# A change to a kernel

A Trainium2 kernel in raw Bass. Each change is traced through the code before it is run; then its result is given, and at the end why.

## The inputs

From the reference program:

~~~python
kernel_name = 'mk_macaron_d4_jaxref_r8_1ab274'
~~~

The reference program's inputs, by name, type and shape:

~~~text
L0_attn_x: float32 [1, 2048, 128]
L0_attn_w_qkv: float32 [128, 384]
L0_attn_w_out: float32 [128, 128]
L0_attn_pos_bias: float32 [44, 16]
L0_attn_scale_embed: float32 [44, 8]
L0_attn_if_gain: float32 [16]
L0_ffn_w_gate: float32 [352, 128]
L0_ffn_w_up: float32 [352, 128]
L0_ffn_w_down: float32 [128, 352]
L1_attn_wq: float32 [128, 128]
L1_attn_bq: float32 [128]
L1_attn_wk: float32 [128, 128]
L1_attn_bk: float32 [128]
L1_attn_wv: float32 [128, 128]
L1_attn_bv: float32 [128]
L1_attn_wo: float32 [128, 128]
L1_attn_bo: float32 [128]
L1_ffn_wqkv: float32 [2, 128, 1536]
L1_ffn_q_scale: float32 [2, 64]
L1_ffn_k_scale: float32 [2, 64]
L1_ffn_wo: float32 [2, 512, 128]
L1_ffn_ln_g: float32 [2, 128]
L1_ffn_ln_b: float32 [2, 128]
L1_ffn_w1: float32 [2, 128, 682]
L1_ffn_b1: float32 [2, 682]
L1_ffn_w2: float32 [2, 341, 128]
L1_ffn_b2: float32 [2, 128]
L2_attn_Wq: float32 [128, 128]
L2_attn_bq: float32 [128]
L2_attn_Wk: float32 [128, 128]
L2_attn_bk: float32 [128]
L2_attn_Wv: float32 [128, 128]
L2_attn_bv: float32 [128]
L2_attn_Wo: float32 [128, 128]
L2_attn_bo: float32 [128]
L2_ffn_w_router: float32 [8, 128]
L2_ffn_w1: float32 [128, 2048]
L2_ffn_w2: float32 [2048, 128]
L3_attn_Wq: float32 [128, 128]
L3_attn_bq: float32 [128]
L3_attn_Wk: float32 [128, 128]
L3_attn_bk: float32 [128]
L3_attn_Wv: float32 [128, 128]
L3_attn_bv: float32 [128]
L3_attn_Wp: float32 [128, 128]
L3_attn_bp: float32 [128]
L3_attn_rel_bias_table: float32 [32, 16]
L3_ffn_Wr: float32 [128, 8]
L3_ffn_br: float32 [8]
L3_ffn_W1: float32 [8, 128, 512]
L3_ffn_b1: float32 [8, 512]
L3_ffn_W2: float32 [8, 512, 128]
L3_ffn_b2: float32 [8, 128]
~~~

## The kernel

This version passes the check below. Parts that the changes do not touch are left out, as marked.

~~~python
from contextlib import ExitStack
import numpy as np
import concourse.bass as bass
from concourse import mybir
ALU = mybir.AluOpType
ACT = mybir.ActivationFunctionType
AXX = mybir.AxisListType.X
F32 = mybir.dt.float32
BF16 = mybir.dt.bfloat16
I32 = mybir.dt.int32
N = 2048
NT = 16
# ... lines 13 to 18 left out
ONES = float(np.frombuffer(np.array([0x3F803F80], np.uint32).tobytes(), np.float32)[0])
def const_arrays():
    f = np.float32
    c = {}
    ident = np.eye(128, dtype=f)
# ... lines 24 to 66 left out
    neg = np.zeros((16, 2, 384), f)
# ... lines 68 to 77 left out
class Queue:
    def __init__(self, sem):
        self.sem, self.count, self.items, self.waited = sem, 0, [], {}
    def wait(self, *tokens):
        for t in tokens:
            if not t:
                continue
            if isinstance(t, list):
                self.wait(*t)
            elif self.waited.get(t[0].num, 0) < t[1]:
                self.waited[t[0].num] = t[1]
                self.items.append(lambda e, t=t: e.wait_ge(t[0], t[1]))
    def do(self, fn, *tokens):
        self.wait(*tokens)
        self.count += 1
        self.items.append(lambda e: fn(e).then_inc(self.sem, 1))
        return (self.sem, self.count)
    def now(self):
        return (self.sem, self.count) if self.count else None
    def tt(self, o, a, b, op, *w):
        return self.do(lambda e: e.tensor_tensor(o, a, b, op), *w)
    def ts(self, o, a, s1, s2, op0, op1, *w):
# ... lines 100 to 104 left out
    def red(self, o, a, op, *w, neg=None, mag=None):
        return self.do(lambda e: e.tensor_reduce(o, a, AXX, op, negate=neg, apply_absolute_value=mag), *w)
    def copy(self, o, a, *w):
        return self.do(lambda e: e.tensor_copy(o, a), *w)
    def act(self, o, a, f, *w, bias=0.0, scale=1.0, acc=None):
        return self.do(lambda e: e.activation(o, a, f, bias=bias, scale=scale, accum_out=acc), *w)
    def fill(self, o, v, *w):
        return self.do(lambda e: e.memset(o, v), *w)
    def recip(self, o, a, *w):
        return self.do(lambda e: e.reciprocal(o, a), *w)
    def mm(self, parts, *w):
        def fn(e):
            for o, l, r, a, z in parts:
                last = e.matmul(o, l, r, start=a, stop=z, skip_group_check=True)
            return last
        return self.do(fn, *w)
    def tr(self, parts, ident, *w):
        def fn(e):
            for o, a in parts:
                k = a.shape[0]
                last = e.transpose(o, a, ident[0:k, 0:k])
            return last
        return self.do(fn, *w)
class DmaSem:
    def __init__(self, sem):
        self.sem, self.count = sem, 0
    def load(self, q, o, a, *w):
        q.wait(*w)
        self.count += 16
        q.items.append(lambda e: e.dma_start(o, a).then_inc(self.sem, 16))
        return (self.sem, self.count)
class Arena:
    def __init__(self, t, size):
        self.t, self.size, self.at = t, size, 0
# ... lines 139 to 157 left out
def bc(a, shape, *at):
    for x in at:
        a = a.unsqueeze(x)
    return a.broadcast_to(list(shape))
class Prog:
    pass
def build(nc, I, out, scr):
    ctx = ExitStack()
    with ctx:
        def sb(name, n):
            return ctx.enter_context(nc.sbuf_tensor(name, [128, n], F32))
        def sem(name):
            return ctx.enter_context(nc.semaphore(name))
        g = Prog()
        g.I, g.scr = I, scr
        g.X = shaped(sb("X", 2048)[:, :], (NT, 128))
        g.XN = shaped(sb("XN", 2048)[:, :], (NT, 128))
        g.XT = sb("XT", 2052)
        g.C = sb("C", 128 * 4 + 16 + 128)
        g.identb = ctx.enter_context(nc.sbuf_tensor("identb", [128, 128], BF16))
        g.st = shaped(sb("st", 96)[:, :], (NT, 6))
        g.mv = shaped(sb("mv", 32)[:, :], (NT, 2))
# ... lines 180 to 182 left out
        g.ar = Arena(sb("AR", 41500), 41500)
        ps = ctx.enter_context(nc.psum_tensor("ps", [128, 4096], F32))
        g.ps = ps
        g.bank = [ps[:, 512 * b:512 * b + 512] for b in range(8)]
        g.free = [None] * 8
        g.early = {}
        V, A, G, P, S = (Queue(sem(n)) for n in ("s_dve", "s_act", "s_pool", "s_pe", "s_sp"))
        g.V, g.A, g.G, g.P, g.S = V, A, G, P, S
# ... lines 191 to 193 left out
        g.d_st = [DmaSem(sem("d_st%d" % i)) for i in range(2)]
        g.d_ms = [DmaSem(sem("d_ms%d" % i)) for i in range(4)]
# ... lines 196 to 199 left out
        g.ident, g.anti, g.shift, g.carry = (g.C[:, 128 * i:128 * i + 128] for i in range(4))
# ... lines 201 to 205 left out
        stages = [l0_ffn, l0_attn, l0_ffn, l1_ffn, l1_attn, l1_ffn,
# ... lines 207 to 212 left out
        S.wait(t, *[(d.sem, d.count) for d in [g.d_scr] + g.d_ps])
        block = ctx.enter_context(nc.Block())
        @block.vector
        def _(e):
# ... lines 217 to 219 left out
        def _(e):
# ... lines 221 to 223 left out
        def _(e):
# ... lines 225 to 227 left out
        def _(e):
# ... lines 229 to 231 left out
        def _(e):
# ... lines 233 to 235 left out
def barrier(g):
    tokens = [q.now() for q in (g.V, g.A, g.G, g.P)]
    for q in (g.V, g.A, g.G, g.P, g.S):
        q.wait(*tokens)
    g.free = [None] * 8
def statistics(g, src, c, *w):
    V, G = g.V, g.G
    ts = [V.do(lambda e, k=k: e.bn_stats(g.st[:, 4 * c + k, :], src[k]), *w) for k in range(4)]
# ... lines 244 to 266 left out
def turn(g, src, dst, ready, scale=None, bias=None, shifted=False, banks=(0, 1)):
    A, V, P = g.A, g.V, g.P
# ... lines 269 to 286 left out
def quant(g, dst, src, ng, m, *w):
    V, G = g.V, g.G
# ... lines 289 to 293 left out
    ts = V.ts(s, s, 1.0 / 6.0, 1e-12, ALU.mult, ALU.max, t)
# ... lines 295 to 303 left out
def l0_ffn(g):
    V, A, G, P, S = g.V, g.A, g.G, g.P, g.S
# ... lines 306 to 308 left out
        g.wr.at = 0
# ... lines 310 to 337 left out
    for c in range(4):
        x4 = g.XN[:, 4 * c:4 * c + 4, :].rearrange("p a (b k) -> p (a b) k", k=16)
        mm = [z[:, 0:32] for z in m[0]]
# ... lines 341 to 362 left out
    def down(c):
# ... lines 364 to 370 left out
        te = [g.free[6], g.free[7]]
        parts = []
# ... lines 373 to 379 left out
    def add(c):
        t = ty[c]
        xs = g.X[:, 4 * c:4 * c + 4, :].rearrange("p a b -> p (a b)")
# ... lines 383 to 391 left out
def l0_attn(g):
    V, A, G, P, S = g.V, g.A, g.G, g.P, g.S
    ar = g.ar
    I = g.I
# ... lines 396 to 438 left out
        for k, dst, o in ((0, QT, 0), (1, KT, PAD), (2, VT, PAD)):
# ... lines 440 to 445 left out
    g.free[2] = g.free[3] = [g.free[2], g.free[3]]
# ... lines 447 to 450 left out
    def score_steps(c):
# ... lines 452 to 459 left out
        def gather(j, first, last):
            gr, b = j // 8, j // 8 % 2
# ... lines 462 to 470 left out
        for gr in range(6):
# ... lines 472 to 480 left out
    def soft_steps(c):
        flat = "p a b -> p (a b)"
# ... lines 483 to 528 left out
    def value_steps(c):
        pair = {}
# ... lines 531 to 547 left out
        def close():
# ... lines 549 to 554 left out
            xs = g.X[:, 4 * c:4 * c + 4, :].rearrange("p a b -> p (a b)")
# ... lines 556 to 569 left out
def weave(*lists):
    order = sorted((a + (b - a) * (i + 0.5) / len(x), k, i) for k, (x, a, b) in enumerate(lists) for i in range(len(x)))
    for _, k, i in order:
        lists[k][0][i]()
def l1_ffn(g):
    V, A, G, P, S = g.V, g.A, g.G, g.P, g.S
    ar = g.ar
    I = g.I
# ... lines 578 to 583 left out
    XF = g.XN
    tx = tn
    for l in range(2):
        ar.at = mark
        g.wr.at = 0
# ... lines 589 to 606 left out
        rq = ar.f32(NT, 256)
        trot = [g.d_ms[c].load(S, rq[:, 4 * c:4 * c + 4, :],
# ... lines 609 to 612 left out
        SQ = ar.f32(1024)
# ... lines 614 to 619 left out
        PB = ar.f32(3, 8, 192)
        PT = ar.f32(8, 128)
        PTP = ar.f32(8, 128, parts=64)
        OT = ar.f32(2, 4, 128)
# ... lines 624 to 627 left out
        tz = [V.fill(g.XT[64:128, 0:1], 0.0), G.fill(KTA[:, :, 0:64], 0.0), G.fill(VP[:, 7, :], 0.0)]
        tT = turn(g, XF, g.XT, tx, shifted=True)
# ... lines 630 to 636 left out
        last = {"t2": None, "sq": None, "s": None}
        qkr, tkt, tqt, trn, te, tp, tv, tpt, tot, tnb, tpr, trq, txo = ({} for _ in range(13))
        h2free, gsfree, htfree = [None] * 2, [None] * 2, [None] * 2
        th2, txt, tht, tb2, txc, txn = ({} for _ in range(6))
        def scale_rotation(i):
            r4 = rq[:, i, :].rearrange("p (a b) -> p a b", a=4)
            trq[i] = G.tt(r4, r4, QS, ALU.mult, trot[i // 4], tw)
        def proj(i, j):
            b = bank()
            t = P.mm([(g.bank[b], g.XT[:, 128 * i:128 * i + 128], WQ[:, 512 * j:512 * j + 512], True, True)],
                     g.free[b], tT[i // 4], tT[max(0, i * 128 - 1) // 512], tz, tw)
            if j < 2:
                sq = A.act(SQ[:, 512 * j:512 * j + 512], g.bank[b], ACT.Square, t, last["sq"])
                tpr[i, j] = b, t, sq
            else:
                tv1 = A.act(VS[:, i % 7, :], g.bank[b], ACT.Copy, t, vfree[i % 7])
                tv2 = V.copy(VP[:, i % 8, :], g.bank[b][64:128, :], tv1, vpfree[i % 8], tz)
# ... lines 654 to 660 left out
        def rotate(i):
# ... lines 662 to 664 left out
            for j in range(2):
                b, t, sq = tpr[i, j]
                src = g.bank[b].rearrange("p (h d) -> p h d", h=8)
                o1 = QK[:, q2, 512 * j:512 * j + 512].rearrange("p (h d) -> p h d", h=8)
                o2 = T2[:, 512 * j:512 * j + 512].rearrange("p (h d) -> p h d", h=8)
                V.tt(o1, src, bc(r4[:, 2 * j, :], [128, 8, 64], 1), ALU.mult, t, sq, trq[i], qkfree[q2])
                V.tt(o2[:, :, 0:32], src[:, :, 32:64], bc(r4[:, 2 * j + 1, 0:32], [128, 8, 32], 1), ALU.mult, last["t2"])
                t = V.tt(o2[:, :, 32:64], src[:, :, 0:32], bc(r4[:, 2 * j + 1, 32:64], [128, 8, 32], 1), ALU.mult)
                g.free[b] = [t, sq]
                ta.append(t)
            tr = V.red(rn[:, r, :], SQ.rearrange("p (a b) -> p a b", b=64), ALU.add, tpr[i, 0][2], tpr[i, 1][2],
                       rnfree[r])
            last["sq"] = tr
            t1 = G.tt(QK[:, q2, :], QK[:, q2, :], T2, ALU.add, ta)
            last["t2"] = t1
            t = G.tt(rn[:, r, :], rn[:, r, :], g.half[:, :], ALU.pow, tr)
            t = G.ts(rn[:, r, :], rn[:, r, :], 1e12, None, ALU.min, None, t)
            ko = QK[:, q2, 512:1024].rearrange("p (h d) -> p h d", h=8)
            t2 = G.tt(ko, ko, bc(rn[:, r, 8:16], [128, 8, 64], 2), ALU.mult, t, t1)
            trn[i] = G.ts(rn[:, r, 0:8], rn[:, r, 0:8], 8.0, None, ALU.mult, None, t)
            qkr[i] = [t1, t2]
        def turn_q(i):
            b = bank()
            t = P.tr([(g.bank[b][:, 128 * k:128 * k + 128], QK[:, i % 3, 128 * k:128 * k + 128]) for k in range(4)],
                     g.ident, g.free[b], qkr[i])
            qkfree[i % 3] = t
            g.free[b] = tqt[i] = A.act(QT[:, i % 2, :, :].rearrange("p a b -> p (a b)"), g.bank[b], ACT.Copy, t,
                                       qtfree[i % 2])
        def turn_k(i):
            b = bank()
            t = P.tr([(g.bank[b][:, 128 * k:128 * k + 128], QK[:, i % 3, 512 + 128 * k:640 + 128 * k]) for k in range(4)],
                     g.ident, g.free[b], qkr[i])
            qkfree[i % 3] = t
            g.free[b] = tkt[i] = A.act(KTA[:, :, 64 + 128 * i:192 + 128 * i],
                                       g.bank[b].rearrange("p (a b) -> p a b", a=4), ACT.Copy, t)
        def place():
            return {h: g.bank[2 * (h % 2) + h // 4][:, 192 * (h // 2 % 2):192 * (h // 2 % 2) + 192] for h in range(8)}
        def scores(i):
            where = place()
            bnd = bc(band[:, 1 if i == 0 else 0, :], [128, 2, 192], 1)
            parts = [(g.bank[b][:, 0:384].rearrange("p (s k) -> p s k", s=2), g.identb[:, :], bnd, True, False)
                     for b in range(4)]
            for h in range(8):
                p = 64 * (h % 2)
                parts.append((where[h], QT[p:p + 64, i % 2, h // 2, :],
                              KTA[p:p + 64, h // 2, 128 * i:128 * i + 192], False, True))
            t = P.mm(parts, tqt[i], tkt[i], tkt.get(i - 1), last["s"], tband)
            qtfree[i % 2] = t
            v = g.ps[:, 0:2048].rearrange("p (a b) -> p a b", a=4)[:, :, 0:384].rearrange("p a (s k) -> p a s k", s=2)
            nv = nb[:, i % 2, :].rearrange("p (a s o) -> p o a s", a=2, s=2)
            for o in range(2):
                t = V.red(nv[:, o], v[:, 2 * o:2 * o + 2], ALU.max, t, nbfree[i % 2], neg=True)
            t = V.tt(nb[:, i % 2, :], nb[:, i % 2, :], rn[:, i % 4, 0:8], ALU.mult, t, trn[i])
            tnb[i] = t
        def exps(i, heads):
            where = place()
            for h in heads:
                te[i] = A.act(PB[:, i % 3, h, :], where[h], ACT.Exp,
                              tnb[i], pbfree[i % 3], scale=rn[:, i % 4, h:h + 1], bias=nb[:, i % 2, h:h + 1],
                              acc=rs[:, i % 3, h:h + 1])
            last["s"] = nbfree[i % 2] = rnfree[i % 4] = te[i]
        def exps0(i):
            exps(i, (0, 1, 2))
        def exps1(i):
            exps(i, (3, 4, 5))
        def exps2(i):
            exps(i, (6, 7))
        def divide(i):
            t = V.recip(rs[:, i % 3, :], rs[:, i % 3, :], te[i])
            tp[i] = V.tt(PB[:, i % 3, :, :], PB[:, i % 3, :, :], bc(rs[:, i % 3, :], [128, 8, 192], 2), ALU.mult, t)
        def turn_weights(i, k):
            b = bank()
            t = P.tr([(g.bank[b][:, 128 * h:128 * h + 128], PB[:, i % 3, 4 * k + h, 64:192]) for h in range(4)],
                     g.ident, g.free[b], tp[i])
            g.free[b] = A.act(PT[:, 4 * k:4 * k + 4, :].rearrange("p a b -> p (a b)"), g.bank[b],
                              ACT.Copy, t, ptfree[0])
            tpt.setdefault(i, []).append(g.free[b])
            b = bank()
            t = P.tr([(g.bank[b][0:64, 128 * h:128 * h + 128], PB[:, i % 3, 4 * k + h, 0:64]) for h in range(4)],
                     g.ident, g.free[b])
            g.free[b] = V.copy(PTP[:, 4 * k:4 * k + 4, :].rearrange("p a b -> p (a b)"),
                               g.bank[b][0:64, :], t, ptfree[0])
            tpt[i].append(g.free[b])
# ... lines 748 to 752 left out
        def values(i):
# ... lines 754 to 756 left out
            for n in range(16):
                h = n // 4 * 2 + n % 2
                o = g.bank[b][64 * (h % 2):64 * (h % 2) + 64, 128 * (h // 2):128 * (h // 2) + 128]
                if n % 4 < 2:
                    parts.append((o, VS[:, i % 7, 64 * h:64 * h + 64], PT[:, h, :], True, False))
                else:
                    parts.append((o, VP[:, vp, 64 * h:64 * h + 64], PTP[:, h, :], False, True))
            t = P.mm(parts, g.free[b], tpt[i], tv[i], tv.get(i - 1), tz)
            ptfree[0] = vfree[i % 7] = vpfree[vp] = t
            g.free[b] = tot[i] = A.act(OT[:, i % 2, :, :].rearrange("p a b -> p (a b)"), g.bank[b], ACT.Copy, t,
                                       otfree[i % 2])
        def outward(i):
            b = bank()
            t = P.mm([(g.bank[b][:, 0:128], OT[:, i % 2, k, :], WO[:, k, :], k == 0, k == 3) for k in range(4)],
                     tot[i], g.free[b])
            otfree[i % 2] = t
            g.free[b] = txo[i] = V.tt(XF[:, i, :], g.bank[b][:, 0:128], XF[:, i, :], ALU.add, t, tT)
        def shift(c):
            own = XF[:, 4 * c:4 * c + 4, :]
            to = [txo[i] for i in range(4 * c, 4 * c + 4)]
            txc[c] = G.copy(XC[:, c, :], XF[:, 4 * c + 3, 64:128], to)
            t1 = G.copy(H2[:, c % 2, :, 0:64], own[:, :, 0:64], to, h2free[c % 2])
# ... lines 779 to 782 left out
            if c:
                parts.append((o[:, 0, :], g.carry, XC[:, c - 1, :], False, True))
            tm = P.mm(parts, to, g.free[b], txc.get(c - 1))
            g.free[b] = t = A.act(H2[:, c % 2, :, 64:128], o, ACT.Copy, tm, h2free[c % 2])
            tb2[c] = G.tt(own, own, bc(B2, [128, 4, 128], 1), ALU.add, tm, txc[c], t1, tw)
            four = [H2[:, c % 2, k, :] for k in range(4)]
            th2[c] = center(g, four, four, c, statistics(g, four, c, t, t1))
        def turn_h(c):
            b = bank()
            t = P.tr([(g.bank[b][:, 128 * k:128 * k + 128], H2[:, c % 2, k, :]) for k in range(4)], g.ident, th2[c],
                     g.free[b])
            h2free[c % 2] = t
            g.free[b] = txt[c] = A.act(g.XT[:, 512 * c:512 * c + 512], g.bank[b], ACT.Identity, t, scale=LG[:, 0:1],
                                       bias=LG[:, 1:2])
        def up(c):
            tht[c] = []
            rh = g.XT[:, 512 * c:512 * c + 512]
            for m in range(3):
                r, n = min(128, 341 - 128 * m), (3 * c + m) % 2
                b1, b0 = bank(), bank()
                t1 = P.mm([(g.bank[b1][0:r, :], W1[:, 341 + 128 * m:341 + 128 * m + r], rh, True, True)], txt[c],
                          g.free[b1])
                t0 = P.mm([(g.bank[b0][0:r, :], W1[:, 128 * m:128 * m + r], rh, True, True)], g.free[b0])
# ... lines 806 to 810 left out
                tht[c].append(t)
        def down(c):
# ... lines 813 to 816 left out
            for k in range(4):
                for m in range(3):
                    r = min(128, 341 - 128 * m)
                    parts.append((g.bank[b][:, 128 * k:128 * k + 128], HT[0:r, c % 2, m, 128 * k:128 * k + 128],
                                  W2[0:r, m, :], m == 0, m == 2))
            htfree[c % 2] = t = P.mm(parts, tht[c], g.free[b])
            xs = XF[:, 4 * c:4 * c + 4, :].rearrange("p a b -> p (a b)")
            g.free[b] = t = V.tt(xs, g.bank[b], xs, ALU.add, t, tb2[c])
# ... lines 825 to 829 left out
        order = ((proj_q, 0), (proj_k, 0), (rotate, 0), (scores, 3), (proj_v, 0), (divide, 4), (turn_k, 2),
# ... lines 831 to 833 left out
        for i in range(NT + 10):
            if i + 1 < NT:
                scale_rotation(i + 1)
            for step, lag in order:
                if 0 <= i - lag < NT:
                    step(i - lag)
            for step, lag in ((down, 13), (up, 12), (turn_h, 11), (shift, 10)):
                if i >= lag and (i - lag) % 4 == 0 and i - lag < NT:
                    step((i - lag) // 4)
        barrier(g)
        tx = [None] * 16
def attn8(g, pre, names, scale, causal):
    V, A, G, P, S = g.V, g.A, g.G, g.P, g.S
    ar = g.ar
    I = g.I
    W = ar.f32(6 if causal else 4, 128)
    bqk = ar.f32(4 if causal else 2)
    bvb = ar.f32(2, 128)
    for k in range(len(names)):
        g.d_w.load(S, W[:, k, :], I[pre + names[k]])
    g.d_w.load(S, bqk, I[pre + "bqk"])
    tw = g.d_w.load(S, bvb, I[pre + "bvo"])
    SK = ar.bf16(2, 2, 4, 2048)
    VV = ar.f32(NT, 16, 9)
    AO = g.XN
    MX = ar.f32(2, 4, 4, 4)
    MN = ar.f32(2, 16)
    MR = ar.f32(2, 16)
    MP = ar.bf16(2, 3, 16)
    MT = ar.bf16(2, 512)
    OT = ar.f32(2, 512)
    RD = ar.f32(2, 4, 4)
    thb = None
    if causal:
        HBB = ar.bf16(4, 16, 256)
        antib = ar.bf16(128)
        V.copy(antib, g.anti)
    mark = ar.at
    ring = 3 if causal else 4
    F = ar.f32(ring, 512)
    R = ar.f32(ring, 512)
    CP = ar.bf16(ring, 3, 512)
    if causal:
        F2 = ar.f32(ring, 512)
        HB = ar.f32(16, 256)
        g.wr.at = 0
        ROT = g.wr.f32(2, 2048)
        trot = g.d_r.load(S, ROT, I["c_rot8"])
    tn = normalize(g, g.X, g.XN)
# ... lines 883 to 890 stand in the diff
        g.d_b.load(S, hot, I["c_hot"])
        g.d_b.load(S, neg, I["c_neg"])
        t = g.d_b.load(S, tab, I["L3_attn_rel_bias_table"])
        t0 = P.mm([(g.bank[6][0:16, 0:384], tab, hot[:, 0:384], True, True)], t, g.free[6])
        t1 = P.mm([(g.bank[7][0:16, 0:384], tab, hot[:, 384:768], True, True)], g.free[7])
        t0 = V.tt(neg[:, 0:384], neg[:, 0:384], g.bank[6][0:16, 0:384], ALU.add, t0)
        t1 = V.tt(neg[:, 384:768], neg[:, 384:768], g.bank[7][0:16, 0:384], ALU.add, t1)
        g.free[6], g.free[7] = t0, t1
        t = g.d_scr.load(S, g.scr["bias"], neg, t0, t1)
        S.wait(t)
        tneg = t
        src = g.scr["bias"]
        def load_bias(v, t):
            for h in range(16):
                ap = bass.AP(src.tensor, src.offset + h * 768 + v * 384, [[1, 128], [1, 256]])
                tl = g.d_h.load(S, HB[:, h, :], ap, t)
            return tl
        tl = load_bias(0, None)
    ff = [None] * ring
    tscr = []
    tf = {}
    def project(m):
        c, k = divmod(m, 2)
        b, n = 2 + k, m % ring
        cols = slice(512 * c, 512 * c + 512)
        t = P.mm([(g.bank[b], W[:, k, :], g.XT[:, cols], True, True)], g.free[b], tT[c], tw)
        t = A.act(F[:, n, :], g.bank[b], ACT.Identity, t, ff[n], bias=bqk[:, k:k + 1])
        g.free[b] = t
        if causal:
            t2 = P.mm([(g.bank[b + 2], W[:, 4 + k, :], g.XT[:, cols], True, True)], g.free[b + 2])
            t2 = A.act(F2[:, n, :], g.bank[b + 2], ACT.Identity, t2, ff[n], bias=bqk[:, 2 + k:3 + k])
            g.free[b + 2] = t2
            t = V.tt(F[:, n, :], F[:, n, :], ROT[:, 0, cols], ALU.mult, t, trot)
            t2 = G.tt(F2[:, n, :], F2[:, n, :], ROT[:, 1, cols], ALU.mult, t2, trot, tones[-1])
            t = [t, t2]
        tf[m] = t
    def part(m):
        c, k = divmod(m, 2)
        n = m % ring
        t = tf[m]
        if causal:
            t = V.tt(F[:, n, :], F[:, n, :], F2[:, n, :], ALU.add, t)
        t1 = A.act(CP[:, n, 0, :], F[:, n, :], ACT.Copy, t)
        t = V.tt(R[:, n, :], F[:, n, :], CP[:, n, 0, :], ALU.subtract, t1)
        tf[m] = t
    def part2(m):
        c, k = divmod(m, 2)
        n = m % ring
        t = A.act(CP[:, n, 1, :], R[:, n, :], ACT.Copy, tf[m])
        t = V.tt(CP[:, n, 2, :], R[:, n, :], CP[:, n, 1, :], ALU.subtract, t)
        ff[n] = g.d_ps[n].load(S, g.scr["parts"][k, :, :, 512 * c:512 * c + 512].rearrange("a p t -> p a t"),
                               CP[:, n, :, :], t)
        tscr.append(ff[n])
    def bias_part(n):
        nonlocal thb, tl
        if n == 0:
            thb = A.act(HBB[:, 3, :, :], HB, ACT.Copy, tl)
            tl = load_bias(1, thb)
        elif n == 1:
            tl = A.act(HBB[:, 0, :, :], HB, ACT.Copy, tl)
            tl = V.tt(HB, HB, HBB[:, 0, :, :], ALU.subtract, tl)
        else:
            tl = A.act(HBB[:, 1, :, :], HB, ACT.Copy, tl)
            thb = V.tt(HBB[:, 2, :, :], HB, HBB[:, 1, :, :], ALU.subtract, tl)
    for m in range(10):
        if causal and m in (3, 7, 9):
            bias_part({3: 0, 7: 1, 9: 2}[m])
        if m >= 2:
            part2(m - 2)
        if m < 8:
            project(m)
        if 1 <= m < 9:
            part(m - 1)
    tall = tscr[-ring:]
    tov = G.fill(VV[:, :, :, 8:9], 1.0, G.now())
    tvv = []
    def project_v(i):
        b = 4 + i % 2
        t = P.mm([(g.bank[b][:, 0:128], g.XT[:, 128 * i:128 * i + 128], W[:, 2, :], True, True)], g.free[b], tT[i // 4])
        g.free[b] = V.tt(VV[:, i, :, 0:8], g.bank[b][:, 0:128].rearrange("p (h d) -> p h d", h=16),
# ... lines 971 to 1146 stand in the diff
    for c in range(4):
        b = 2 + c % 2
        t = P.mm([(g.bank[b][:, 128 * k:128 * k + 128], g.XT[:, 512 * c + 128 * k:512 * c + 128 * k + 128], W[:, 3, :],
                   True, True) for k in range(4)], tT[c], g.free[b])
        xs = g.X[:, 4 * c:4 * c + 4, :].rearrange("p a b -> p (a b)")
        g.free[b] = V.tt(xs, g.bank[b], xs, ALU.add, t, tb)
        settled(g, c, g.free[b])
def l1_attn(g):
    attn8(g, "L1a_", ("wq", "wk", "wv", "wo"), 0.25, False)
def l3_attn(g):
    attn8(g, "L3a_", ("wq", "wk", "wv", "wo", "wqr", "wkr"), 8.0 ** -0.5, True)
def l2_attn(g):
    V, A, G, P, S = g.V, g.A, g.G, g.P, g.S
    ar = g.ar
    I = g.I
    W = ar.f32(4, 128)
    bq = ar.f32(2)
    bb = ar.f32(3, 128)
    sc = ar.f32(NT, 2)
    for k, n in enumerate(("wq", "wk", "wv", "wo")):
        g.d_w.load(S, W[:, k, :], I["L2a_" + n])
    g.d_w.load(S, bq, I["L2a_bq"])
    g.d_w.load(S, bb, I["L2a_bb"])
    tw = g.d_w.load(S, sc, I["c_sc"])
    QT = ar.f32(2048)
    KV = ar.f32(2, 256)
    VO = ar.f32(NT, 130)
    KS = ar.f32(NT, 2, 128)
    R4 = ar.f32(2, 144)
    T1 = ar.f32(2, 144)
    T3 = ar.f32(2, 144)
    tn = normalize(g, g.X, g.XN)
    tT = turn(g, g.XN, g.XT, tn)
    to = G.fill(VO[:, :, 128:130], 1.0)
    tq = []
    for c in range(4):
        b = 2 + c % 2
        t = P.mm([(g.bank[b], W[:, 0, :], g.XT[:, 512 * c:512 * c + 512], True, True)], tT[c], g.free[b], tw)
        g.free[b] = A.act(QT[:, 512 * c:512 * c + 512], g.bank[b], ACT.Relu, t, bias=bq[:, 0:1])
        tq.append(g.free[b])
    kvf = [None, None]
    tk = []
    for i in range(NT):
        b = 4 + i % 2
        t = P.mm([(g.bank[b][:, 0:256], g.XT[:, 128 * i:128 * i + 128],
                   W[:, 1:3, :].rearrange("p a b -> p (a b)"), True, True)], g.free[b], tT[i // 4])
        t1 = V.tt(KV[:, i % 2, 0:128], g.bank[b][:, 0:128], bb[:, 0, :], ALU.add, t, kvf[i % 2])
        t2 = V.tt(VO[:, i, 0:128], g.bank[b][:, 128:256], bb[:, 1, :], ALU.add)
        g.free[b] = t2
        for k in range(2):
            t = V.ts(KS[:, i, k, :], KV[:, i % 2, 0:128], 0.0, sc[:, i, k:k + 1], ALU.max, ALU.mult, t1)
        kvf[i % 2] = t
        tk += [t, t2]
    for k in range(2):
        t = P.mm([(g.bank[6 + k][:, 0:129], KS[:, i, k, :], VO[:, i, 0:129], i == 0, i == NT - 1) for i in range(NT)],
                 g.free[6 + k], tk, to)
        V.tt(R4[:, k, 0:128], g.bank[6 + k][:, 0:128], g.blk8, ALU.mult, t)
        g.free[6 + k] = tr4 = V.ts(R4[:, k, 128:144], g.blk, g.bank[6 + k][:, 128:129], None, ALU.mult, None)
    tf = [None, None]
    tao = []
    for i in range(NT):
        b = 2 + i % 2
        q = i % 2
        t = P.mm([(g.bank[b][:, 0:288], QT[:, 128 * i:128 * i + 128], R4.rearrange("p a b -> p (a b)"), True, True)],
                 g.free[b], tq, tr4)
        t = V.ts(T1[:, q, :], g.bank[b][:, 0:144], sc[:, i, 0:1], None, ALU.mult, None, t, tf[q])
        t = V.stt(T3[:, q, :], g.bank[b][:, 144:288], sc[:, i, 1:2], T1[:, q, :], ALU.mult, ALU.add, t)
        g.free[b] = t
        t = V.ts(T3[:, q, 128:144], T3[:, q, 128:144], 1e-4, None, ALU.max, None, t)
        t = V.recip(T3[:, q, 128:144], T3[:, q, 128:144], t)
        t = V.tt(g.XN[:, i, :].rearrange("p (h d) -> p h d", h=16), T3[:, q, 0:128].rearrange("p (h d) -> p h d", h=16),
                 bc(T3[:, q, 128:144], [128, 16, 8], 2), ALU.mult, t, tT)
        tf[q] = t
        tao.append(t)
    tb = G.tt(g.X, g.X, bc(bb[:, 2, :], [128, NT, 128], 1), ALU.add, tn, tw)
    g.P.wait(tk)
    tT = turn(g, g.XN, g.XT, tao)
    for c in range(4):
        b = 4 + c % 2
        t = P.mm([(g.bank[b][:, 128 * k:128 * k + 128], g.XT[:, 512 * c + 128 * k:512 * c + 128 * k + 128], W[:, 3, :],
                   True, True) for k in range(4)], tT[c], g.free[b])
        xs = g.X[:, 4 * c:4 * c + 4, :].rearrange("p a b -> p (a b)")
        g.free[b] = V.tt(xs, g.bank[b], xs, ALU.add, t, tb)
        settled(g, c, g.free[b])
def moe(g, nf, top2):
    V, A, G, P, S = g.V, g.A, g.G, g.P, g.S
    ar = g.ar
    I = g.I
# ... lines 1235 to 1253 left out
    L = ar.f32(NT, 8)
    L2 = ar.f32(NT, 8)
    m = ar.f32(NT)
    BE = ar.f32(NT, 64)
    TM = ar.f32(NT, 64)
    tn = normalize(g, g.X, g.XN)
    tT = turn(g, g.XN, g.XT, tn)
    t = P.mm([(g.bank[2][:, 8 * i:8 * i + 8], g.XT[:, 128 * i:128 * i + 128], WR, True, True) for i in range(NT)],
             tT, tw, g.free[2])
    lg = g.bank[2][:, 0:128].rearrange("p (i e) -> p i e", e=8)
    if top2:
        t = V.copy(L, lg, t)
    else:
        t = V.tt(L, lg, bc(BR, [128, NT, 8], 1), ALU.add, t, tw)
    g.free[2] = t
    s8, s88 = [128, NT, 8], [128, NT, 8, 8]
    t = V.red(m, L, ALU.max, t)
    t = V.tt(L, L, bc(m, s8, 2), ALU.subtract, t)
    t = A.act(L, L, ACT.Exp, t)
    t = V.red(m, L, ALU.add, t)
    t = V.recip(m, m, t)
    t = V.tt(L, L, bc(m, s8, 2), ALU.mult, t)
    be = BE.rearrange("p i (e j) -> p i e j", e=8)
    tm = TM.rearrange("p i (e j) -> p i e j", e=8)
    pe, pj = bc(L, s88, 3), bc(L, s88, 2)
    last = t
    for i in range(NT):
        t = V.tt(be[:, i], pj[:, i], pe[:, i], ALU.is_gt, last)
        t2 = V.tt(tm[:, i], pj[:, i], pe[:, i], ALU.is_equal)
    t = V.tt(TM, TM, bc(LT[:, 0, :, :].rearrange("p a b -> p (a b)"), [128, NT, 64], 1), ALU.mult, t2, tw)
    t = V.tt(BE, BE, TM, ALU.add, t)
    tr = V.red(L2.rearrange("p i e -> p (i e)"), BE.rearrange("p i (e j) -> p (i e) j", e=8), ALU.add, t)
    if top2:
        t = V.stt(L2, L2, 1.5, L, ALU.is_lt, ALU.mult, tr)
        t = V.red(m, L2, ALU.add, t)
        t = V.recip(m, m, t)
        t = V.ts(m, m, 0.5, None, ALU.mult, None, t)
        tg = V.tt(L2, L2, bc(m, s8, 2), ALU.mult, t)
    else:
        t = V.tt(BE, BE, bc(LT[:, 1, :, :].rearrange("p a b -> p (a b)"), [128, NT, 64], 1), ALU.add, tr)
        for i in range(NT):
            t2 = V.tt(tm[:, i], be[:, i], pj[:, i], ALU.mult, t)
        t2 = V.red(BE[:, :, 0:8], TM.rearrange("p i (e j) -> p i e j", e=8), ALU.add, t2, t)
        t3 = V.ts(BE[:, :, 8:16], L2, 0.5, None, ALU.is_lt, None, t)
        t = V.ts(BE[:, :, 0:8], BE[:, :, 0:8], 0.8, None, ALU.is_lt, None, t2)
        t = V.tt(BE[:, :, 0:8], BE[:, :, 0:8], BE[:, :, 8:16], ALU.max, t, t3)
        t = V.tt(L2, BE[:, :, 0:8], L, ALU.mult, t)
        tg = V.ts(L2, L2, 0.5, None, ALU.mult, None, t)
    hf = {}
    n = 0
    txs = [None] * NT
    for e in range(8):
        for c in range(4):
            th = []
            for m1 in range(nf):
                b = n % 4
                n += 1
                t = P.mm([(g.bank[b], W1[:, e, 128 * m1:128 * m1 + 128], g.XT[:, 512 * c:512 * c + 512], True, True)],
# ... lines 1312 to 1315 left out
                elif m1 % 2 or e == 0:
                    t = A.act(o, g.bank[b], ACT.Relu, t, hf.get((m1, c)), bias=B1[:, e, m1:m1 + 1])
                else:
                    t = V.ts(o, g.bank[b], B1[:, e, m1:m1 + 1], 0.0, ALU.add, ALU.max, t, hf.get((m1, c)))
                g.free[b] = t
                th.append(t)
# ... lines 1322 to 1326 left out
    if not top2:
        for c in range(4):
            b = c % 2
            t = P.tr([(g.bank[b][0:8, 128 * k:128 * k + 128], L2[:, 4 * c + k, :]) for k in range(4)], g.ident,
                     tg, g.free[b])
            g.free[b] = A.act(GT[:, 512 * c:512 * c + 512], g.bank[b][0:8, :], ACT.Copy, t)
            t = g.free[b]
            b = 6 + c % 2
            t = P.mm([(g.bank[b][:, 128 * k:128 * k + 128], GT[:, 512 * c + 128 * k:512 * c + 128 * k + 128], B2,
                       True, True) for k in range(4)], t, g.free[b])
            xs = g.X[:, 4 * c:4 * c + 4, :].rearrange("p a b -> p (a b)")
            g.free[b] = V.tt(xs, g.bank[b], xs, ALU.add, t, txs[4 * c:4 * c + 4])
            settled(g, c, g.free[b])
def moe_down(g, what, HT, W2, L2, nf, hf, tg, txs):
    e, c, th = what
    b = 4 + (4 * e + c) % 4
    parts = []
    for k in range(4):
        for m1 in range(nf):
            parts.append((g.bank[b][:, 128 * k:128 * k + 128], HT[:, m1, 512 * c + 128 * k:512 * c + 128 * k + 128],
                          W2[:, e, m1, :], m1 == 0, m1 == nf - 1))
    t = g.P.mm(parts, th, g.free[b])
# ... lines 1349 to 1354 left out
    g.free[b] = txs[4 * c + 3]
# ... lines 1356 to 1361 left out
def lay_out(x):
    a = {k: np.ascontiguousarray(v) for k, v in x.items()}
    rep = lambda v: np.ascontiguousarray(np.broadcast_to(v, (128,) + v.shape))
    o = {}
    o["L0_attn_x"] = np.ascontiguousarray(a["L0_attn_x"].reshape(NT, 128, 128).transpose(1, 0, 2))
# ... lines 1367 to 1385 left out
    for pre, src, names, tr in (("L1a_", "L1_attn_", ("wq", "wk", "wv", "wo"), True),
                                ("L3a_", "L3_attn_", ("Wq", "Wk", "Wv", "Wp"), False),
                                ("L2a_", "L2_attn_", ("Wq", "Wk", "Wv", "Wo"), True)):
        for d, n in zip(("wq", "wk", "wv", "wo"), names):
            w = a[src + n]
            o[pre + d] = np.ascontiguousarray(w.T) if tr else w
            if src == "L3_attn_" and d in ("wq", "wk"):
                o[pre + d + "r"] = np.ascontiguousarray(w[:, half8])
        bo = a[src + ("bp" if src == "L3_attn_" else "bo")]
        if pre == "L2a_":
            o[pre + "bq"] = np.ascontiguousarray(np.stack([a[src + "bq"], a[src + "bq"]], 1))
            o[pre + "bb"] = rep(np.stack([a[src + "bk"], a[src + "bv"], bo], 0))
        else:
            b4 = [a[src + "bq"], a[src + "bk"]]
            if src == "L3_attn_":
                b4 += [v[half8] for v in b4]
            o[pre + "bqk"] = np.ascontiguousarray(np.stack(b4, 1))
            o[pre + "bvo"] = rep(np.stack([a[src + "bv"], bo], 0))
# ... lines 1404 to 1414 left out
def program(nc, arrays):
    named, I = {}, {}
    for name, v in arrays.items():
        named["in_" + name] = v
        I[name] = nc.dram_tensor("in_" + name, v.shape, mybir.dt.from_np(v.dtype), kind="ExternalInput").ap()
    out = nc.dram_tensor("out_0", (128, NT, 128), F32, kind="ExternalOutput").ap()
    scr = {"parts": nc.dram_tensor("scr_parts", (2, 3, 128, 2048), BF16, kind="Internal").ap(),
           "bias": nc.dram_tensor("scr_bias", (16, 768), F32, kind="Internal").ap()}
    build(nc, I, out, scr)
    return named
def kernel(**inputs):
# ... lines 1426 to 1431 left out
    return np.ascontiguousarray(got.transpose(1, 0, 2)).reshape(1, N, 128)
~~~

## The check

Each version is built for the chip and then run in the instruction-level simulator with its race detector on. The run must end, and the outputs must be finite and agree with the reference within bounds. A version can fail by a data race, a semaphore race, a deadlock, NaN or inf, wrong values, a read of memory that it has not written, or a refusal by the build. The simulator fills memory that was never written with NaN and refuses most reads of bytes that still belong to an earlier tile.

## Change 1, to the kernel above

~~~diff
--- before.py
+++ after.py
@@ -883,8 +883,12 @@
     tT = turn(g, g.XN, g.XT, tn)
     tones = []
     for s in range(2):
-        for kind, v in ((1, ONES), (0, 0.0)):
-            tones.append(G.fill(SK[64:67, s, kind, :, :].rearrange("p a b -> p (a b)").bitcast(F32), v, G.now()))
+        for o in range(2):
+            G.fill(SK[32 + 32 * (o + 1):35 + 32 * (o + 1), s, 1, o:4:2, :].bitcast(F32), ONES, G.now())
+            G.fill(SK[32 + 32 * (o + 1):35 + 32 * (o + 1), s, 0, o:4:2, :].bitcast(F32), 0.0, G.now())
+        for kind in range(2):
+            tones.append(G.fill(SK[32:64, s, kind, 1:4:2, :].bitcast(F32), 0.0, G.now()))
+    tones = [tones[1], tones[3]]
     if causal:
         xn = VV.rearrange("p a b c -> p (a b c)")
         hot, neg, tab = xn[0:32, 0:768], xn[0:16, 768:1536], xn[0:32, 1536:1552]
@@ -971,176 +975,247 @@
                          bvb[:, 0, :].rearrange("p (h d) -> p h d", h=16), ALU.add, t, tw)
         tvv.append(g.free[b])
     PAIRS = [(0, 0), (0, 1), (1, 0), (1, 1), (0, 2), (2, 0), (1, 2), (2, 1), (2, 2)]
+    ROWS = ((0, 8, 16, 24, 32, 40, 48, 56, 67), (64, 72, 80, 88, 99, 0, 8, 16, 24))
+    ALL = ((0, 75), (0, 107))
+    SOME = ((0, 64), (64, 107))
+    MAXROW = (64, 96)
     tload = {}
     skf = [None, None]
+    def max_fill(s, kind, v, *w):
+        for o in range(2):
+            t = G.fill(SK[MAXROW[o]:MAXROW[o] + 3, s, kind, o:4:2, :].bitcast(F32), v, *w)
+        return t
     def load(gr):
         s = gr % 2
-        S.wait(*tall, skf[s])
-        S.wait(tones[2 * s + 1])
-        for kind in range(2):
+        S.wait(*tall, skf[s], tones[s])
+        for kind in (1, 0):
             for n, pr in enumerate(PAIRS):
-                row = 8 * n if n < 8 else 67
-                src = g.scr["parts"][kind, pr[kind], 32 * gr:32 * gr + 32, :].rearrange("(h d) t -> d h t", d=8)
-                t = g.d_st[s].load(S, SK[row:row + 8, s, kind, :, :], src)
-        tload[gr] = [t, tones[2 * s + 1]] if gr < 2 else [
-            t, G.fill(SK[64:67, s, 0, :, :].rearrange("p a b -> p (a b)").bitcast(F32), 0.0, skf[s], G.now())]
+                for o in range(2):
+                    row = ROWS[o][n]
+                    src = g.scr["parts"][kind, pr[kind], 32 * gr:32 * gr + 32, :].rearrange("(h d) t -> d h t", d=8)
+                    t = g.d_st[s].load(S, SK[row:row + 8, s, kind, o:4:2, :], src[:, o:4:2, :])
+        tload[gr] = [t, tones[s]] if gr < 2 else [t, max_fill(s, 0, 0.0, skf[s], G.now())]
     PB = HB.rearrange("p a b -> p (a b)").rearrange("p (a b) -> p a b", a=4) if causal else ar.f32(4, 1024)
+    PB = [PB[:, x, :] for x in range(4)] + [g.XT[:, 1024 * x:1024 * x + 1024] for x in range(2)]
     load(0)
     for i in range(NT):
         project_v(i)
     load(1)
-    mxf, mpf, otf = [None] * 2, [None] * 2, [None] * 2
-    pbf = [thb] * 4
-    r1 = [0]
-    npb = [0]
-    tm = {}
-    tpv = {}
+    O = 4
     stages = [(gr, qc) for gr in range(4) for qc in range(4)]
-    def max_parts(n, st):
-        qc = stages[n][1]
-        i = 4 * qc + st % 4
-        keys = 128 * (i + 1) if causal else N
-        return [(n, st, kc) for kc in range((keys + 511) // 512)]
-    def max_step(n, st, kc):
+    last_kt = [4 * qc + 3 if causal else NT - 1 for gr, qc in stages]
+    mxf, mpf, mtf, otf = ([None] * 2 for _ in range(4))
+    pbf = [thb] * 4 + [P.now()] * 2
+    tm, te, tot = {}, {}, {}
+    ring = [0]
+    def max_bank():
+        b = 5 + ring[0] % 3
+        ring[0] += 1
+        return b
+    def keys_of(n, st):
+        return 128 * (4 * stages[n][1] + st + 1) if causal else N
+    def max_step(n, h, st, kc):
         gr, qc = stages[n]
-        s = gr % 2
-        h, i = st // 4, 4 * qc + st % 4
-        keys = 128 * (i + 1) if causal else N
-        w = min(512, keys - 512 * kc)
-        b = 5 + r1[0] % 3
-        r1[0] += 1
+        s, i = gr % 2, 4 * qc + st
+        w = min(512, keys_of(n, st) - 512 * kc)
+        b = max_bank()
         near = []
         if causal:
             lo, hi = max(128 * (i - 1), 512 * kc), min(128 * (i + 1), 512 * kc + w)
             if hi > lo:
                 near = [(g.bank[b][:, lo - 512 * kc:hi - 512 * kc], antib,
                          HBB[:, 3, 4 * gr + h, lo - 128 * (i - 1):hi - 128 * (i - 1)], False, True)]
-        parts = [(g.bank[b][:, 0:w], SK[0:75, s, 0, h, 128 * i:128 * i + 128],
-                  SK[0:75, s, 1, h, 512 * kc:512 * kc + w], True, not near)]
+        r0, r1 = SOME[h % 2]
+        parts = [(g.bank[b][:, 0:w], SK[r0:r1, s, 0, h, 128 * i:128 * i + 128],
+                  SK[r0:r1, s, 1, h, 512 * kc:512 * kc + w], True, not near)]
         t = P.mm(parts + near, g.free[b], tload[gr], thb)
-        g.free[b] = V.red(MX[:, n % 2, h, st % 4, kc:kc + 1], g.bank[b][:, 0:w], ALU.max, t, mxf[n % 2])
-    def max_rows(n):
-        gr, qc = stages[n]
-        s = gr % 2
-        q = n % 2
-        last = V.now()
-        if causal:
-            nk = qc + 1
-        else:
-            nk = 4
+        g.free[b] = V.red(MX[:, n % 2, h, st, kc:kc + 1], g.bank[b][:, 0:w], ALU.max, t, mxf[n % 2])
+    def max_close(n):
+        q, nk = n % 2, (stages[n][1] + 1 if causal else 4)
         mv = MX[:, q, :, :, 0:nk].rearrange("p h i k -> p (h i) k")
-        t = V.red(MN[:, q, :], mv, ALU.max, last, neg=True)
+        t = V.red(MN[:, q, :], mv, ALU.max, V.now(), neg=True)
         mxf[q] = t
         t = V.copy(MP[:, q, 0, :], MN[:, q, :], t, mpf[q])
         t = V.tt(MR[:, q, :], MN[:, q, :], MP[:, q, 0, :], ALU.subtract, t)
         t = V.copy(MP[:, q, 1, :], MR[:, q, :], t)
-        t = V.tt(MP[:, q, 2, :], MR[:, q, :], MP[:, q, 1, :], ALU.subtract, t)
-        b = 5 + r1[0] % 3
-        r1[0] += 1
+        tm[n] = V.tt(MP[:, q, 2, :], MR[:, q, :], MP[:, q, 1, :], ALU.subtract, t)
+    def max_rows(n):
+        gr, qc = stages[n]
+        q, s = n % 2, gr % 2
+        b = max_bank()
         v = g.bank[b].bitcast(BF16)[0:12, 0:512]
         mp = MP[:, q, :, :].rearrange("p a b -> p (a b)")
-        t = P.tr([(v[:, 128 * i:128 * i + 128], mp[:, i:48:4]) for i in range(4)], g.identb, t, g.free[b])
+        t = P.tr([(v[:, 128 * i:128 * i + 128], mp[:, i:48:4]) for i in range(4)], g.identb, tm[n], g.free[b])
         mpf[q] = t
-        t = V.copy(MT[0:12, q, :], v, t, mtf[q])
-        g.free[b] = t
+        g.free[b] = t = V.copy(MT[0:12, q, :], v, t, mtf[q])
         for a in range(3):
-            tm[n] = g.d_ms[n % 4].load(S, SK[64 + a:65 + a, s, 0, :, 512 * qc:512 * qc + 512], MT[4 * a:4 * a + 4, q, :], t)
+            for h in range(4):
+                r = MAXROW[h % 2] + a
+                tm[n] = g.d_ms[n % 4].load(S, SK[r:r + 1, s, 0, h, 512 * qc:512 * qc + 512],
+                                           MT[4 * a + h:4 * a + h + 1, q, :], t)
         mtf[q] = tm[n]
-    mtf = [None, None]
-    O = 4
-    def exp_step(n, kt, us):
+    def low(n, kt):
+        return max(0, 128 * (kt - 4 * stages[n][1])) if causal else 0
+    def exp_step(n, kt, u, x):
         gr, qc = stages[n]
-        s = gr % 2
-        lo = 0
-        if causal:
-            if kt > 4 * qc + 3:
-                return
-            lo = max(0, 128 * (kt - 4 * qc))
-        w = 512 - lo
-        for u in us:
-            b = 2 * u
-            ts = []
-            for k in range(2):
-                h = 2 * u + k
-                o = g.bank[b + k][:, lo:512]
-                near = []
-                if causal:
-                    a, z = max(128 * kt, 512 * qc), min(128 * kt + 256, 512 * qc + 512)
-                    if z > a:
-                        near = [(g.bank[b + k][:, a - 512 * qc:z - 512 * qc], antib,
-                                 HBB[:, m, 4 * gr + h, a - 128 * kt:z - 128 * kt], False, m == 2)
-                                for m in range(3)]
-                ts.append(P.mm([(o, SK[0:75, s, 1, h, 128 * kt:128 * kt + 128],
-                                 SK[0:75, s, 0, h, 512 * qc + lo:512 * qc + 512], True, not near)] + near,
-                               g.free[b + k], tm[n], tload[gr], thb))
-            x = npb[0] % 4
-            npb[0] += 1
-            src = g.ps[:, 512 * b:512 * b + 1024].rearrange("p (a b) -> p a b", a=2)[:, :, lo:512]
-            dst = PB[:, x, :].rearrange("p (a b) -> p a b", a=2)[:, :, lo:512]
-            te = A.act(dst, src, ACT.Exp, ts, pbf[x], scale=scale)
-            g.free[b] = g.free[b + 1] = te
-            pend.append((n, kt, u, x, te, lo))
-    pend = []
-    def pv():
-        n, kt, u, x, te, lo = pend.pop(0)
-        gr, qc = stages[n]
-        last = (4 * qc + 3) if causal else NT - 1
-        parts = []
+        s, lo, b = gr % 2, low(n, kt), 2 * u
+        ts = []
         for k in range(2):
             h = 2 * u + k
-            parts.append((g.bank[O][32 * h:32 * h + 9, lo:512], VV[:, kt, 4 * gr + h, :],
-                          PB[:, x, 512 * k + lo:512 * k + 512], kt == 0, kt == last))
-        t = P.mm(parts, te, g.free[O] if kt == 0 else None, tvv, tov)
-        pbf[x] = t
-        if kt == last and u == 1:
-            finish(n, t)
-    def finish(n, t):
+            near = []
+            if causal:
+                a, z = max(128 * kt, 512 * qc), min(128 * kt + 256, 512 * qc + 512)
+                if z > a:
+                    near = [(g.bank[b + k][:, a - 512 * qc:z - 512 * qc], antib,
+                             HBB[:, m, 4 * gr + h, a - 128 * kt:z - 128 * kt], False, m == 2)
+                            for m in range(3)]
+            r0, r1 = ALL[h % 2]
+            ts.append(P.mm([(g.bank[b + k][:, lo:512], SK[r0:r1, s, 1, h, 128 * kt:128 * kt + 128],
+                             SK[r0:r1, s, 0, h, 512 * qc + lo:512 * qc + 512], True, not near)] + near,
+                           g.free[b + k], tm[n], tload[gr], thb))
+        src = g.ps[:, 512 * b:512 * b + 1024].rearrange("p (a b) -> p a b", a=2)[:, :, lo:512]
+        dst = PB[x].rearrange("p (a b) -> p a b", a=2)[:, :, lo:512]
+        te[n, kt, u] = A.act(dst, src, ACT.Exp, ts, pbf[x], scale=scale)
+        g.free[b] = g.free[b + 1] = te[n, kt, u]
+    def value_step(n, kt, xs):
+        gr, lo = stages[n][0], low(n, kt)
+        parts = [(g.bank[O][32 * h:32 * h + 9, lo:512], VV[:, kt, 4 * gr + h, :],
+                  PB[xs[h // 2]][:, 512 * (h % 2) + lo:512 * (h % 2) + 512], kt == 0, kt == last_kt[n])
+                 for h in range(4)]
+        t = P.mm(parts, te[n, kt, 0], te[n, kt, 1], g.free[O] if kt == 0 else None, tvv, tov)
+        pbf[xs[0]] = pbf[xs[1]] = t
+        if kt == last_kt[n]:
+            q = n % 2
+            if stages[n][1] == 3:
+                skf[stages[n][0] % 2] = t
+                if stages[n][0] + 2 < 4:
+                    load(stages[n][0] + 2)
+            g.free[O] = tot[n] = A.act(OT[:, q, :], g.bank[O], ACT.Copy, t, otf[q])
+    def finish(n):
         gr, qc = stages[n]
-        q = n % 2
-        if qc == 3:
-            skf[gr % 2] = t
-        t = V.copy(OT[:, q, :], g.bank[O], t, otf[q])
-        g.free[O] = t
-        b = 5 + r1[0] % 3
-        r1[0] += 1
+        q, b = n % 2, max_bank()
         t = P.tr([(g.bank[b][:, 128 * k:128 * k + 128], OT[:, q, 128 * k:128 * k + 128]) for k in range(4)],
-                 g.ident, t, g.free[b])
+                 g.ident, tot[n], g.free[b])
         otf[q] = t
         v = g.bank[b].rearrange("p (i h d) -> p i h d", i=4, h=4)
         t = V.recip(RD[:, q, :, :], v[:, :, :, 8], t)
-        for i in range(4):
-            g.free[b] = V.tt(AO[:, 4 * qc + i, 32 * gr:32 * gr + 32].rearrange("p (h d) -> p h d", h=4),
-                             v[:, i, :, 0:8], bc(RD[:, q, i, :], [128, 4, 8], 2), ALU.mult, t)
-        if qc == 3 and gr + 2 < 4:
-            load(gr + 2)
+        g.free[b] = V.tt(AO[:, 4 * qc:4 * qc + 4, 32 * gr:32 * gr + 32].rearrange("p i (h d) -> p i h d", h=4),
+                         v[:, :, :, 0:8], bc(RD[:, q, :, :], [128, 4, 4, 8], 3), ALU.mult, t)
     V.fill(g.bank[O], 0.0, g.free[O])
     g.free[O] = V.now()
-    steps = [(n, kt, u) for n in range(16) for kt in range(4 * stages[n][1] + 4 if causal else 16) for u in range(2)]
-    ahead = []
-    at = 0.0
-    for n in range(16):
-        size = 2.0 * (4 * stages[n][1] + 4 if causal else 16)
-        items = [x for st in range(16) for x in max_parts(n, st)]
-        ahead += [(at + size * (k + 1) / len(items), max_step, x) for k, x in enumerate(items)]
-        at += size
-        ahead.append((at, max_rows, (n,)))
-    done = 0
-    def run_ahead(to):
-        nonlocal done
-        while done < len(ahead) and ahead[done][0] <= to:
-            ahead[done][1](*ahead[done][2])
-            done += 1
-    def lead(j):
-        return min(40, 9 + 2.75 * j if causal else 33 + j / 4)
-    run_ahead(lead(0))
-    for j, x in enumerate(steps):
-        exp_step(x[0], x[1], [x[2]])
-        run_ahead(lead(j) + j + 0.5)
-        if len(pend) > 2:
-            pv()
-        run_ahead(lead(j) + j + 1)
-    while pend:
-        pv()
+    def plan():
+        exps = [(n, kt, u) for n in range(16) for kt in range(last_kt[n] + 1) for u in range(2)]
+        vals = [(n, kt) for n in range(16) for kt in range(last_kt[n] + 1)]
+        maxes = [[(h, st, kc) for st in range(4) for kc in range((keys_of(n, st) + 511) // 512)
+                  for h in (0, 1)] + [(h, st, kc) for st in range(4)
+                                      for kc in range((keys_of(n, st) + 511) // 512) for h in (2, 3)]
+                 for n in range(16)]
+        flat = [(n,) + x for n in range(16) for x in maxes[n]]
+        left = [len(x) for x in maxes]
+        bank = [0.0, 0.0, 0.0]
+        LAT, SWITCH = 0.1, 0.09
+        pe = act = dve = 0.0
+        mode, pair = None, None
+        rows_at, rows_ready, closed, out_ready = {}, {}, {}, {}
+        adone, vdone = [], []
+        ne = nv = nm = 0
+        ofree = 0.0
+        order = []
+        rows_due, fin_due = [], []
+        while nv < len(vals) or fin_due or rows_due:
+            cand = []
+            free = bank[ring_sim[0] % 3]
+            if rows_due:
+                cand.append((max(pe, closed[rows_due[0]] + LAT, free), 0, "r"))
+            if fin_due:
+                cand.append((max(pe, out_ready[fin_due[0]] + LAT, free), 1, "f"))
+            if ne < len(exps):
+                n, kt, u = exps[ne]
+                if n in rows_ready and ne // 2 - nv < 3:
+                    r = max(pe, rows_ready[n])
+                    if ne >= 2:
+                        r = max(r, adone[ne - 2] + LAT)
+                    cand.append((r, 2 + max(0.0, act - pe), "e"))
+            if nv < len(vals) and 2 * nv + 1 < ne:
+                n, kt = vals[nv]
+                r = max(pe, adone[2 * nv + 1] + LAT)
+                if kt == 0:
+                    r = max(r, ofree + LAT)
+                cand.append((r, 2 + (0.6 if ne // 2 - nv >= 2 else 1.2), "v"))
+            cur = exps[min(ne, len(exps) - 1)][0]
+            if nm < len(flat) and flat[nm][0] <= cur + 1:
+                cand.append((max(pe, free), 2 + max(0.0, dve - pe), "m"))
+            soon = min(c[0] for c in cand)
+            now = [c for c in cand if c[0] <= soon + 0.03]
+            start, _, what = min(now, key=lambda c: (c[1], c[0]))
+            new_mode = {"e": 0, "r": 0, "f": 0, "v": 1, "m": 2}[what]
+            if mode is not None and new_mode != mode:
+                start += SWITCH
+            mode = new_mode
+            if what == "e":
+                n, kt, u = exps[ne]
+                w = 512 - low(n, kt)
+                pe = start + 2 * w / 2400.0 + 0.01
+                if causal and kt >= 4 * stages[n][1] - 1:
+                    pe += 0.6
+                act = max(act, pe + LAT)
+                if ne // 2 >= 3:
+                    act = max(act, vdone[ne // 2 - 3] + LAT)
+                act += 0.172 + 2 * w / 1200.0
+                adone.append(act)
+                order.append(("e", n, kt, u, ne % 6))
+                ne += 1
+            elif what == "v":
+                n, kt = vals[nv]
+                pe = start + 4 * (512 - low(n, kt)) / 2400.0 + 0.01
+                vdone.append(pe)
+                order.append(("v", n, kt, ((2 * nv) % 6, (2 * nv + 1) % 6)))
+                nv += 1
+                if kt == last_kt[n]:
+                    act = max(act, pe + LAT) + 0.6
+                    ofree = out_ready[n] = act
+                    fin_due.append(n)
+            elif what == "m":
+                n, h, st, kc = flat[nm]
+                w = min(512, keys_of(n, st) - 512 * kc)
+                if pair is not None and pair[1] != h % 2 and order[-1][0] == "m":
+                    pe = max(pair[0], start - w / 2400.0) + w / 2400.0 + 0.01
+                    pair = None
+                else:
+                    pair = (start, h % 2)
+                    pe = start + w / 2400.0 + 0.01
+                if causal and 512 * kc + w > 128 * (4 * stages[n][1] + st - 1):
+                    pe += 0.13
+                dve = max(dve, pe + LAT) + 0.065 + w / 960.0
+                bank[ring_sim[0] % 3] = dve + LAT
+                ring_sim[0] += 1
+                order.append(("m", n, h, st, kc))
+                nm += 1
+                left[n] -= 1
+                if not left[n]:
+                    dve += 0.9
+                    closed[n] = dve
+                    rows_due.append(n)
+                    order.append(("c", n))
+            elif what == "r":
+                n = rows_due.pop(0)
+                pe = start + 0.35
+                dve = max(dve, pe + LAT) + 0.6
+                bank[ring_sim[0] % 3] = dve + LAT
+                ring_sim[0] += 1
+                rows_ready[n] = dve + 3.0
+                order.append(("r", n))
+            else:
+                n = fin_due.pop(0)
+                pe = start + 0.5
+                dve = max(dve, pe + LAT) + 0.7
+                bank[ring_sim[0] % 3] = dve + LAT
+                ring_sim[0] += 1
+                order.append(("f", n))
+        return order
+    ring_sim = [0]
+    for x in plan():
+        {"e": exp_step, "v": value_step, "m": max_step, "c": max_close, "r": max_rows, "f": finish}[x[0]](*x[1:])
     tao = [V.now()] * NT
     tb = G.tt(g.X, g.X, bc(bvb[:, 1, :], [128, NT, 128], 1), ALU.add, tw, G.now())
     tT = turn(g, AO, g.XT, tao)
~~~

### Trace

**Step 1. Hunks in order.**
- Fills: SK rows 64:67 (heads 0, 2) and 96:99 (heads 1, 3) take ones in kind 1 and zeros in kind 0. Rows 32:64 of the odd heads are zeroed in both kinds. `tones` shrinks to two tokens.
- `load`: rows come from `ROWS[o]`, two DMAs per pair, on `d_st[s]`.
- PB: two slots are added inside `g.XT`.
- Max steps: row ranges `SOME`, banks 5 to 7 by `max_bank`. `max_close` is split from `max_rows`, which now issues 12 DMAs on `d_ms[n % 4]`.
- Exps use ranges `ALL`. `value_step` does four heads into bank 4. ScalarE evacuates the bank, and `finish` uses one four-dimensional multiply.
- `plan()` makes the issue order.

**Step 2. Are all contracted SK rows written?**
Even head, `(0, 75)`: pairs 0..7 fill rows 0..63, the maximum is at 64..66, and pair 8 is at 67..74. No gap.
Odd head, `(0, 107)`: pairs 5..8 fill 0..31, zeros 32..63, pairs 0..3 fill 64..95, the maximum 96..98, and pair 4 fills 99..106. No gap.
Loads and fills share no row of one head. Both kinds carry the same row for the same pair, so the products match, and all nine are summed once.

**Step 3. Do the token indices hold?**
Four appends run in the order s0k0, s0k1, s1k0, s1k1, so `[tones[1], tones[3]]` is the last fill per s. Every fill waits on `G.now()` and every G instruction increments the one semaphore, so that count covers the earlier fills, including the unappended ones. `project` uses `tones[-1]`, which is the last fill. Closed.

**Step 4. Partial range for the maximum.**
Odd heads use `(64, 107)`: pairs (0,0), (0,1), (1,0), (1,1), (0,2), plus rows 96..98. Query rows 96..98 are zero for this stage's columns until `max_rows(n)` writes them. Even heads use pairs 0..7 only. The omitted products are small residual terms. The result is only a shift subtracted from every key of a row, and it cancels in the division by column 8. No wrong values from this.

**Step 5. Are the operands legal on TensorE?**
Both operands start at partition 64 with 43 rows, which fits a row tile at 64. Even heads start at 0 with 64 rows. The Trainium skill on PSUM warns that different row tiles must not write one bank at the same time. An even step takes bank 5 and the next odd step bank 6. A return to bank 5 waits on `g.free[5]`, the reduce. The `near` product spans all 128 rows, the full array rather than another row tile of the same mode, and follows its own bank's matmul in program order. `scores` mixes full and half contractions in one bank too, though that alone proves nothing. The Trainium skill's statement that matmuls start and complete in program order closes it.

**Step 6. XT as exp slots 4 and 5.**
`pbf = [thb] * 4 + [P.now()] * 2` is evaluated after all 16 `project_v` calls, so the ScalarE write waits for every matmul reading XT. Slots cover columns 0:1024 and 1024:2048 of 2052. The final `turn` rewrites XT. Its transposes are later on P than every value matmul, and an evacuation waiting on their token waits on a larger count of the same semaphore. The left-out lines of `turn` are not printed, but its transposes must feed its copies.

**Step 7. Slot rotation.**
Exp `ne` uses slot `ne % 6`; value `nv` uses `2nv % 6` and `(2nv+1) % 6`. First trips: exps 0 to 5 use slots 0..5. Exp 6 needs `6//2 - nv < 3`, so value 0 has been issued and `pbf[0]` holds its token. Exp 7 has the same condition. In general value `ne//2 - 3` is issued first. `value_step` needs both `te` entries, and `2 * nv + 1 < ne` supplies them. Last trip: `ne` is at its end, values drain, and pending finishes drain because the loop condition includes `fin_due`.

**Step 8. Can the plan order break a table entry?**
`tm[n]` is first the VectorE token, then the DMA token. An exp requires `n in rows_ready`, set when "r" is emitted, so it waits on the DMA. Maxes of n need `cur >= n-1`, hence all exps and rows of n-2 are emitted, and `mpf[q]`, `mxf[q]`, `mtf[q]` are current. `otf[q]` needs `finish(n)` before the last value of n+2. Finish has priority 1 and becomes a candidate as soon as `pe` passes its bank time, roughly a microsecond later, against many steps per stage. Candidates never run empty: with exps blocked, either a max of `cur` or its rows remain.

**Step 9. Reloads.**
`load(2)` follows stage 3's last value, and maxes of stage 8 start only when `cur` is 7, so `tload[2]` exists. `skf` is the P token after all group 0 reads. `max_fill` waits on it, and the P wait on `tload` orders the fill before the later maximum DMAs. All tokens refer to work issued earlier in the list, so no cycle can form.

**Step 10. DMA semaphores.**
`d_st[s]`: 36 loads, 576, then 1152. The second batch is issued after `skf`, whose P matmul came after P waited 576. `d_ms`: 12 × 16 = 192 per stage. Stage n+4 issues only after P waited for stage n (exps) and V waited at copy n+2. No wait can be met by the wrong increments.

**Step 11. Bank 4 and finish.**
Each head has its own quadrant, and start at kt 0 covers all 512 columns (`low` is 0). The unwritten rows were zeroed by `V.fill(g.bank[O], 0.0, ...)`. The next stage's kt 0 waits for ScalarE's copy. The new multiply has free shape [4, 4, 8]; the Trainium skill gives `tensor_tensor` three 3-D patterns, beside the partition count, and only one input is in PSUM. RD broadcasts as [128,4,4,8] correctly.

**Step 12. Names.**
`ring` is rebound to a list, and `project`, `part`, `part2` read it late, but they ran already and `tall` was cut earlier. The PB comprehension reads the old PB before the rebinding. No use of `r1`, `npb` or `pend` as outer names remains. The multi-dimensional `.bitcast(F32)` has a contiguous last dimension of even length, which is regular.

**Step 13. Weighing.**
No fault was found. The riskiest new access is ScalarE writing XT, closed by `[P.now()] * 2`. Residual doubt lies in builder acceptance of the strided bitcast and the 43-row operand at partition 64. The forecast is a pass.

Verdict before the run: it passes the check (chance of passing: 83 in 100).

### Result

The version passed the check. It also gave the right result on a Trainium2 chip.

## Why change 1 passed

A near version failed with a data race:

~~~text
RaceCondition: Single-core race (core 0)
READ(AR) without proper synchronization with prior op WRITE(AR) which is Activation instruction #2216, but this READ is only synchronized with Activation instructions through #2215.
Prior Instruction I-15472 : ACT Activation wait:S[s_pe]>=4478 out=[dt.float32@AR_set+36948:[[41500, 128], [512, 2], [1, 256]]] in=[dt.float32@ps_set+256:[[4096, 128], [512, 2], [1, 256]], 0, 0.3535533905932738, 0] func=ActivationFunctionType.Exp  update:S[s_act]++1
[cut]
~~~

From that version to this one (the hunks that bear on the fault; 2 others are left out):

~~~diff
--- before.py
+++ after.py
@@ -997,4 +997,5 @@
         tload[gr] = [t, tones[s]] if gr < 2 else [t, max_fill(s, 0, 0.0, skf[s], G.now())]
     PB = HB.rearrange("p a b -> p (a b)").rearrange("p (a b) -> p a b", a=4) if causal else ar.f32(4, 1024)
+    PB = [PB[:, x, :] for x in range(4)] + [g.XT[:, 1024 * x:1024 * x + 1024] for x in range(2)]
     load(0)
     for i in range(NT):
@@ -1005,5 +1006,5 @@
     last_kt = [4 * qc + 3 if causal else NT - 1 for gr, qc in stages]
     mxf, mpf, mtf, otf = ([None] * 2 for _ in range(4))
-    pbf = [thb] * 4
+    pbf = [thb] * 4 + [P.now()] * 2
     tm, te, tot = {}, {}, {}
     ring = [0]
@@ -1159,9 +1160,9 @@
                     pe += 0.6
                 act = max(act, pe + LAT)
-                if ne // 2 >= 2 and ne // 2 - 2 < len(vdone):
-                    act = max(act, vdone[ne // 2 - 2] + LAT)
+                if ne // 2 >= 3:
+                    act = max(act, vdone[ne // 2 - 3] + LAT)
                 act += 0.172 + 2 * w / 1200.0
                 adone.append(act)
-                order.append(("e", n, kt, u, ne % 4))
+                order.append(("e", n, kt, u, ne % 6))
                 ne += 1
             elif what == "v":
@@ -1169,5 +1170,5 @@
                 pe = start + 4 * (512 - low(n, kt)) / 2400.0 + 0.01
                 vdone.append(pe)
-                order.append(("v", n, kt, ((2 * nv) % 4, (2 * nv + 1) % 4)))
+                order.append(("v", n, kt, ((2 * nv) % 6, (2 * nv + 1) % 6)))
                 nv += 1
                 if kt == last_kt[n]:
~~~

The exposed place is the reuse of exp slots. `exp_step` writes its slot after waiting on `pbf[x]`, and that token protects only value matmuls already queued when the exp is queued. The plan lets exp `ne` go ahead while `ne // 2 - nv < 3`.

With six slots, exp 6 returns to slot 0 and needs `nv` at least 1. Value 0 has then put its token in `pbf[0]`, and each later exp in turn follows value `ne // 2 - 3`. The last two slots lie in `g.XT`; `[P.now()] * 2`, taken after all `project_v` calls, keeps ScalarE from writing there while those matmuls read.

The near version kept the same guard over `ne % 4`. Exps 4 and 5 could be queued with `nv` still 0 and would overwrite slots 0 and 1 under old tokens. Value 0, queued later, waits only on exps 0 and 1.

The message fits: the read of AR is ordered through Activation #2215, and the Exp writing AR is #2216. It does not name the read; likely a value matmul. If exps 4 and 5 precede it, P has waited through exp 3 for its banks, one short of exp 4. The rule comes from the code: the exp lead must not exceed the slot count.

The trace in hindsight. The forecast was right. Step 7 decided it: six slots against `ne // 2 - nv < 3`, with exp 6 behind value 0. Step 6 supplied the XT half.

Step 8 is false at "either a max of `cur` or its rows remain": at `ne` 6 and `nv` 0 the exps are blocked by the lead limit after stage 0's maxes and rows are done, and value 0 is the candidate sure to be there (maxes of stage 1 may remain too). Its "roughly a microsecond later" for finish is an estimate, not a bound; finish is in `cand` from its stage's last value on, and can be taken once its start, set by `pe`, `out_ready` and its bank, is within 0.03 of the soonest.

Step 6 leans on left-out lines of `turn`, as it says. Step 5's last sentence claims too much: matmuls that start and complete in program order can still overlap in time, so that order alone does not keep two writes to one bank apart. The pass settles builder acceptance of the strided bitcast, the 43-row operand and the four-dimensional multiply.

To carry over. When a reordering planner picks buffer slots and the reuse token is recorded only as each reader is queued, compare the planner's maximum lead with the slot count: here a lead of three pairs needs six slots, not four.
